# A change to a kernel

A Trainium2 kernel in raw Bass. Each change is traced through the code before it is run; then its result is given, and at the end why.

## The inputs

From the reference program:

~~~python
kernel_name = 'mk_adaln_d1_jaxref_r4_3fa73c'
~~~

The reference program's inputs, by name, type and shape:

~~~text
L0_attn_h_t: float32 [4, 1024, 256]
L0_attn_W_DQ: float32 [256, 32]
L0_attn_b_DQ: float32 [32]
L0_attn_W_UQ: float32 [32, 1024]
L0_attn_b_UQ: float32 [1024]
L0_attn_W_DKV: float32 [256, 32]
L0_attn_b_DKV: float32 [32]
L0_attn_W_UK: float32 [32, 1024]
L0_attn_b_UK: float32 [1024]
L0_attn_W_UV: float32 [32, 1024]
L0_attn_b_UV: float32 [1024]
L0_attn_W_QR: float32 [32, 256]
L0_attn_b_QR: float32 [256]
L0_attn_W_KR: float32 [256, 32]
L0_attn_b_KR: float32 [32]
L0_attn_W_O: float32 [1024, 256]
L0_attn_b_O: float32 [256]
L0_ffn_router_w: float32 [8, 256]
L0_ffn_w1: float32 [8, 256, 1024]
L0_ffn_b1: float32 [8, 1024]
L0_ffn_w2: float32 [8, 1024, 256]
L0_ffn_b2: float32 [8, 256]
L0_c: float32 [4, 256]
L0_wmod: float32 [256, 1536]
~~~

## The kernel

This version passes the check below. Parts that the changes do not touch are left out, as marked.

~~~python
from contextlib import ExitStack
import numpy as np
import concourse.bass as bass
from concourse import mybir
fp32 = mybir.dt.float32
fp16 = mybir.dt.float16
bf16 = mybir.dt.bfloat16
i32 = mybir.dt.int32
u32 = mybir.dt.uint32
ALU = mybir.AluOpType
ACT = mybir.ActivationFunctionType
AX = mybir.AxisListType
P = 128
B, S, D = 4, 1024, 256
H, DK, DC, DR = 8, 128, 32, 32
E, F = 8, 1024
N = B * S
CAP = -(-3 * N // (2 * E))
KD = D // P
ST = S // P
NT = N // P
SLOTS = E * CAP
ET = CAP // P
FT = F // P
HALF = 512
LR = DC + DR
QROWS = 3 * DC + 2
SCALE = float(DK + DR) ** -0.5
# ... lines 29 to 41 stand in the diff
            return ctx.enter_context(nc.semaphore(name))
        def sb(scope, name, shape, dt=fp32):
            return scope.enter_context(nc.sbuf_tensor(name, shape, dt))
        def ps(scope, name, shape, dt=fp32):
            return scope.enter_context(nc.psum_tensor(name, shape, dt))
        ident = sb(ctx, "ident", [P, P])
# ... lines 48 to 50 left out
        mod = sb(ctx, "mod", [P, B, 4, D])
        GA, SB_, CB, GB = range(4)
# ... lines 53 to 55 left out
        b1T = cols[:, 0:64].rearrange("p (e f) -> p e f", e=E)
        rwT = cols[:, 64:80].rearrange("p (e k) -> p k e", e=E)
        rev = sb(ctx, "rev", [P, E])
        first_slot = sb(ctx, "first_slot", [P, E])
# ... lines 60 to 66 stand in the diff
        def wait_apart(eng, *waits):
            waits = [(sm, value if isinstance(value, int) else eng.compute_val(value)) for sm, value in waits]
            eng.wait_ge(const_v, 1)
            for sm, value in waits:
                eng.wait_ge(sm, value)
        inner = ExitStack()
        KA = sb(inner, "KA", [P, N], fp16)
# ... lines 74 to 76 left out
        VV = sb(inner, "VV", [P, NT, VP], fp16)
        GQ = sb(inner, "GQ", [QROWS, H, P], fp16)
        mz = sb(inner, "mz", [P, ST, LR + 1], fp16)
        one = ExitStack()
# ... lines 81 to 92 left out
        iota_i = sb(one, "iota_i", [P, 2 * E + 1], i32)
        silc = sb(one, "silc", [P, B, KD])
        silrep = sb(one, "silrep", [P, B, KD, P])
        bvrep = sb(one, "bvrep", [P, H, P])
        onesrow = sb(one, "onesrow", [1, P])
        shiftT = sb(one, "shiftT", [P, 4, B])
# ... lines 99 to 105 stand in the diff
        rstd = sb(one, "rstd", [P, ST])
        xn = sb(one, "xn", [P, ST, D])
        hT = sb(one, "hT", [P, KD, S])
# ... lines 109 to 121 left out
        const_p = sem("const_p")
# ... lines 123 to 143 left out
        with nc.Block() as block:
            @block.sync
            def _(sp):
                def load(dst, src, sm):
                    sp.dma_start(dst, src).then_inc(sm, 16)
# ... lines 149 to 158 left out
                for r in range(2):
                    row = b_UQ.rearrange("(a n) -> a n", a=1)
# ... lines 161 to 164 left out
                load_x(1)
                load(wo[:], W_O.rearrange("(h d) n -> d h n", d=DK), wo_in)
                load(bo[:], b_O.rearrange("(a n) -> a n", a=1), wo_in)
# ... lines 168 to 177 stand in the diff
                def load(dst, src, sm):
                    ac.dma_start(dst, src).then_inc(sm, 16)
                load(rows[80:88, :], c.rearrange("b (k p) -> (b k) p", p=P), rows_in)
# ... lines 181 to 205 left out
                for b in range(B):
# ... lines 207 to 212 left out
                    nc.scalar.activation(CQ[0:3 * DC, b * S:(b + 1) * S], q_ps[0:3 * DC, :], ACT.Identity,
                                         bias=bq[:]).then_inc(hi_done, 1)
# ... lines 215 to 217 left out
            def _(pool):
                nc.gpsimd.memset(ident[:], 0.0).then_inc(const_p, 1)
                nc.gpsimd.memset(ident16[:], 0.0).then_inc(const_p, 1)
                nc.gpsimd.memset(upto16[:], 1.0).then_inc(const_p, 1)
                pool.wait_ge(const_p, 3)
                for m in (ident, ident16):
                    nc.gpsimd.affine_select(out=m[:], in_=m[:], compare_op=ALU.not_equal, fill=1.0, base=0,
                                            pattern=[[-1, P]], channel_multiplier=1).then_inc(const_p, 1)
# ... lines 226 to 232 stand in the diff
                for n, (dst, value) in enumerate(fills):
                    pool.wait_ge(const_p, 9 + n)
                    nc.gpsimd.memset(dst, value).then_inc(const_p, 1)
                pool.wait_ge(const_p, 15)
                pool.wait_ge(const_v, 2)
                for b in range(B):
                    pool.wait_ge(ln_var, b + 1)
                    nc.gpsimd.tensor_tensor(rstd[:], vare[:], minus_half[:], ALU.pow).then_inc(ln_rstd, 1)
            @block.vector
# ... lines 242 to 247 stand in the diff
                        nc.vector.bn_stats(stats[:, t, :], xs[:, b * ST + t, :]).then_inc(ln_v, 1)
                    v.wait_ge(ln_v, b * (2 * ST) + ST)
                    for t in range(ST):
                        nc.vector.bn_aggr(mv[:, t, :], stats[:, t, :]).then_inc(ln_v, 1)
                    v.wait_ge(ln_v, (b + 1) * (2 * ST))
                    nc.vector.tensor_scalar(vare[:], mv[:, :, 1], EPS, None, ALU.add).then_inc(ln_var, 1)
# ... lines 254 to 341 left out
                def turn(b):
                    for g in range(2):
                        te.wait_ge(ln_xn, b * ST + 4 * g + 4)
                        for k in range(KD):
                            n = 4 * b + 2 * g + k
                            if n >= 2:
                                te.wait_ge(hT_ready, n - 1)
                            for t in range(4):
                                last = nc.tensor.transpose(t_ps[n % 2][:, t * P:(t + 1) * P],
                                                           xn[:, 4 * g + t, k * P:(k + 1) * P], ident[:])
                            last.then_inc(xT_ready, 1)
# ... lines 353 to 435 left out
        projb = latents.enter_context(nc.sbuf_tensor("projb", [P, B, KD, D], fp32, side="right"))
        o_n = latents.enter_context(nc.sbuf_tensor("o_n", [P, NT, D], fp32, side="right"))
# ... lines 438 to 494 left out
        with nc.Block() as block:
# ... lines 496 to 607 left out
                def prepare(b):
                    nc.gpsimd.tensor_tensor(projb[:, b, :, :], proj[:],
                                            mod[:, b, GA, :].unsqueeze(1).broadcast_to([P, KD, D]), ALU.mult).then_inc(scaled, 1)
                    if b:
                        pool.wait_ge(biased, b)
                    nc.gpsimd.tensor_tensor(gbias[:], attn_bias[:], mod[:, b, GA, :], ALU.mult).then_inc(gbias_done, 1)
                    pool.wait_ge(gbias_done, b + 1)
                    nc.gpsimd.tensor_tensor(x1[:, b * ST:(b + 1) * ST, :], x1[:, b * ST:(b + 1) * ST, :],
                                            gbias[:].unsqueeze(1).broadcast_to([P, ST, D]), ALU.add).then_inc(biased, 1)
# ... lines 617 to 638 left out
            def _(v):
# ... lines 640 to 667 left out
                for p, k in slots():
# ... lines 669 to 681 left out
                        query_low(p + 3, 0)
                    if k == 0 and is_head(p + 2):
# ... lines 684 to 692 stand in the diff
        var3 = sb(three, "var3", [P, NT])
        rstd3 = sb(three, "rstd3", [P, NT])
# ... lines 695 to 703 left out
        pos = sb(three, "pos", [P, ST])
        start_of = sb(three, "start_of", [P, ST])
        kept = sb(three, "kept", [P, ST])
# ... lines 707 to 713 stand in the diff
        tr_ps = [ps(three, f"tr_ps{n}", [P, KD, P]) for n in range(2)]
        lp_ps = [ps(three, f"lp_ps{n}", [P, 2, ST, E]) for n in range(2)]
# ... lines 716 to 718 left out
        x1_done = sem("x1_done")
# ... lines 720 to 724 left out
        divided = sem("divided")
        modulated = sem("modulated")
        turned = sem("turned")
        turned_out = sem("turned_out")
        logits = sem("logits")
# ... lines 730 to 738 stand in the diff
        def rounds():
            for g in range(NG + 3):
                for j in range(GROUP):
                    yield g, j, GROUP * g + j
# ... lines 743 to 748 stand in the diff
                    ac.wait_ge(o_turned, n + 1)
                    if n >= 2:
                        ac.wait_ge(projected, n - 1)
                    nc.scalar.activation(stage[:, n % 2, :, :], oT_ps[n % 2][:], ACT.Copy).then_inc(staged, 1)
# ... lines 753 to 759 stand in the diff
                        ac.wait_ge(logits, n - 1)
                    nc.scalar.activation(hsT[:, n % 2, :, :], tr_ps[n % 2][:], ACT.Copy).then_inc(turned_out, 1)
                def exponentials(b):
                    ac.wait_ge(route, b * NROUTE + R_BELOW)
# ... lines 764 to 769 stand in the diff
                    if 0 <= n - SCALE_LAG < NT:
                        divide(n - SCALE_LAG)
                    if 0 <= n - TURN_LAG < NT:
# ... lines 773 to 778 stand in the diff
                    at = slice(g * GROUP, (g + 1) * GROUP)
                    pool.wait_ge(var3_done, g + 1)
# ... lines 781 to 789 stand in the diff
                        pool.wait_ge(modulated, n + ST)
# ... lines 791 to 796 stand in the diff
                    if 0 <= n - SCALE_LAG < NT:
# ... lines 798 to 806 stand in the diff
                def residual(n):
                    v.wait_ge(projected, n + 1)
                    V.tensor_tensor(x1[:, n, :], a_ps[n % 2][:, 0:D], x1[:, n, :], ALU.add).then_inc(x1_done, 1)
                def spread(n):
                    v.wait_ge(x1_done, n + 1)
                    V.bn_stats(st3[:, n, :], x1[:, n, :]).then_inc(stat3, 1)
                def moments(n):
                    v.wait_ge(stat3, n + 1)
                    V.bn_aggr(mv3[:, n, :], st3[:, n, :]).then_inc(mean3, 1)
                def variances(g):
                    at = slice(g * GROUP, (g + 1) * GROUP)
                    v.wait_ge(mean3, (g + 1) * GROUP)
# ... lines 819 to 825 stand in the diff
                rev_w = rev[:].unsqueeze(1).broadcast_to([P, ST, E])
                first_w = first_slot[:].unsqueeze(1).broadcast_to([P, ST, E])
                def choose(b):
                    lg_ps = lp_ps[b % 2][:, 0, :, :]
                    at = b * NROUTE
# ... lines 831 to 848 left out
                def place(b):
                    at = b * NROUTE + 7
                    tiles = slice(b * ST, (b + 1) * ST)
# ... lines 852 to 855 left out
                    V.tensor_reduce(pos[:], picked[:], AX.X, ALU.add).then_inc(route, 1)
                    v.wait_ge(route, at + 2)
                    if b:
                        V.tensor_tensor(earlier[:], earlier[:], seen[:], ALU.add).then_inc(route, 1)
                    else:
# ... lines 861 to 880 stand in the diff
                    if 0 < n <= NT:
                        moments(n - 1)
# ... lines 883 to 886 left out
                        spread(n)
                    if j == 1 and routed_at(g) is not None:
# ... lines 889 to 894 stand in the diff
                def turn_heads(n):
                    if n >= 2:
                        te.wait_ge(staged, n - 1)
                    for k in range(KD):
                        last = nc.tensor.transpose(oT_ps[n % 2][:, k, :], o_n[:, n, k * P:(k + 1) * P], ident[:])
                    last.then_inc(o_turned, 1)
                def project(n):
# ... lines 902 to 904 left out
                    for a in range(KD):
                        last = mm(a_ps[n % 2][:, 0:D], stage[:, n % 2, a, :], projb[:, n // ST, a, :], start=a == 0, stop=a == KD - 1)
                    last.then_inc(projected, 1)
                def turn(n):
                    te.wait_ge(modulated, n + 1)
                    if n >= 2:
                        te.wait_ge(turned_out, n - 1)
                    for k in range(KD):
                        last = nc.tensor.transpose(tr_ps[n % 2][:, k, :], hs[:, n, k * P:(k + 1) * P], ident[:])
                    last.then_inc(turned, 1)
# ... lines 915 to 934 left out
                for g, j, n in rounds():
# ... lines 936 to 941 left out
                    if 0 <= n - TURN_LAG < NT:
                        turn(n - TURN_LAG)
                    if j == 2 and routed_at(g) is not None:
# ... lines 945 to 1192 stand in the diff
def kernel(**inputs):
    import concourse.bacc as bacc
# ... lines 1195 to 1205 left out
~~~

## The check

Each version is built for the chip and then run in the instruction-level simulator with its race detector on. The run must end, and the outputs must be finite and agree with the reference within bounds. A version can fail by a data race, a semaphore race, a deadlock, NaN or inf, wrong values, a read of memory that it has not written, or a refusal by the build. The simulator fills memory that was never written with NaN and refuses most reads of bytes that still belong to an earlier tile.

## Change 1, to the kernel above

~~~diff
--- before.py
+++ after.py
@@ -29,13 +29,17 @@
 EPS = 1e-5
 VC = 2 * DC + 1
 VP = 2 * DC + 2
+ROW = D + 4
+NOBODY = 1 << 20
 QRING = 3
 def adaln_block(nc, h_t, W_DQ, b_DQ, W_UQ, b_UQ, W_DKV, b_DKV, W_UK, b_UK, W_UV, b_UV, W_QR, b_QR,
                 W_KR, b_KR, W_O, b_O, router_w, w1, b1, w2, b2, c, wmod, out):
     x_tiles = h_t.rearrange("b (t p) d -> p (b t) d", p=P)
     out_tiles = out.rearrange("b (t p) d -> p (b t) d", p=P)
-    xbuf = nc.dram_tensor("xbuf", [SLOTS + P, D], fp32).ap()
-    ybuf = nc.dram_tensor("ybuf", [SLOTS, D], fp32).ap()
+    xbuf = nc.dram_tensor("xbuf", [SLOTS + P, ROW], fp32).ap()
+    tbuf = nc.dram_tensor("tbuf", [N, 2 * D], fp32).ap()
+    tbuf_tiles = tbuf.rearrange("(t p) d -> p t d", p=P)
+    out_rows = out.rearrange("b s d -> (b s) d")
     ctx = ExitStack()
     with ctx:
         def sem(name):
@@ -60,7 +64,6 @@
         trash = sb(ctx, "trash", [P, 1])
         minus_half = sb(ctx, "minus_half", [P, ST])
         x1 = sb(ctx, "x1", [P, NT, D])
-        slot_of = sb(ctx, "slot_of", [P, NT], u32)
         gate_of = sb(ctx, "gate_of", [P, NT])
         zeroed = sem("zeroed")
         const_v = sem("const_v")
@@ -99,7 +102,7 @@
         uqT = sb(one, "uqT", [P, H, P])
         ukvT = sb(one, "ukvT", [P, H, 2 * DC])
         G = sb(one, "G", [QROWS, H, P])
-        zeros = sb(one, "zeros", [P, 7 * D])
+        zeros = sb(one, "zeros", [P, 7, ROW])
         stats = sb(one, "stats", [P, ST, 6])
         mv = sb(one, "mv", [P, ST, 2])
         vare = sb(one, "vare", [P, ST])
@@ -168,10 +171,10 @@
                 load(wm[:, :, 2 * D:6 * D], wm_k[:, :, 2 * D:6 * D], gates_in)
                 load_x(2)
                 load_x(3)
-                sp.wait_ge(const_v, 1)
+                sp.wait_ge(const_v, 3)
                 for n in range((SLOTS + P) // (7 * P)):
                     sp.dma_start(xbuf[n * 7 * P:(n + 1) * 7 * P, :].rearrange("(p r) d -> p (r d)", p=P),
-                                 zeros[:]).then_inc(zeroed, 16)
+                                 zeros[:].rearrange("p r d -> p (r d)")).then_inc(zeroed, 16)
                 sp.wait_ge(zeroed, 16 * ((SLOTS + P) // (7 * P)))
             @block.scalar
             def _(ac):
@@ -226,7 +229,7 @@
                 nc.gpsimd.affine_select(out=upto16[:], in_=upto16[:], compare_op=ALU.is_ge, fill=0.0, base=0,
                                         pattern=[[1, P]], channel_multiplier=-1).then_inc(const_p, 1)
                 nc.gpsimd.iota(iota_i[:, 0:E], pattern=[[-1, E]], base=E, channel_multiplier=0).then_inc(const_p, 1)
-                nc.gpsimd.iota(iota_i[:, E:2 * E], pattern=[[CAP, E]], base=0, channel_multiplier=0).then_inc(const_p, 1)
+                nc.gpsimd.iota(iota_i[:, E:2 * E], pattern=[[CAP, E]], base=-1, channel_multiplier=0).then_inc(const_p, 1)
                 nc.gpsimd.iota(iota_i[:, 2 * E:2 * E + 1], pattern=[[0, 1]], base=SLOTS, channel_multiplier=1).then_inc(const_p, 1)
                 fills = ((ones16[:], 1.0), (onesrow[:], 1.0), (mz[:], 0.0), (VV[:, :, 2 * DC:VP], 1.0),
                          (KB[LR:LR + 1, :], -1.0), (CQ[3 * DC:QROWS, :], 1.0))
@@ -242,6 +245,8 @@
             def _(v):
                 nc.vector.memset(zeros[:], 0.0).then_inc(const_v, 1)
                 nc.vector.memset(minus_half[:], -0.5).then_inc(const_v, 1)
+                v.wait_ge(const_v, 2)
+                nc.vector.memset(zeros[:].bitcast(i32)[:, :, D:D + 1], NOBODY).then_inc(const_v, 1)
                 def spread(b):
                     v.wait_ge(x_in[b], 16)
                     for t in range(ST):
@@ -684,9 +689,25 @@
                         query_low(p + 2, 1)
                 add_halves(HEADS - 1)
         inner.close()
+        four = ExitStack()
+        w1f = sb(four, "w1f", [P, KD, F])
+        w2f = sb(four, "w2f", [P, FT, D])
+        w1h = sb(four, "w1h", [P, 2, KD, F], fp16)
+        w1l = sb(four, "w1l", [P, 2, KD, F], fp16)
+        w2h = sb(four, "w2h", [P, 2, FT, D], fp16)
+        w2l = sb(four, "w2l", [P, 2, FT, D], fp16)
+        w1_e = w1.rearrange("e (k p) f -> e p k f", p=P)
+        w2_e = w2.rearrange("e (f p) d -> e p f d", p=P)
+        w_in = sem("w_in")
+        w_high = sem("w_high")
+        w_low = sem("w_low")
+        tokens_out = sem("tokens_out")
+        gates_out = sem("gates_out")
+        scattered = sem("scattered")
         three = ExitStack()
         stage = sb(three, "stage", [P, 2, KD, P])
-        hs = sb(three, "hs", [P, NT, D])
+        hs = sb(three, "hs", [P, NT, ROW])
+        gb_row = sb(three, "gb_row", [P, 2, ST, D])
         hsT = sb(three, "hsT", [P, 2, KD, P])
         st3 = sb(three, "st3", [P, NT, 6])
         mv3 = sb(three, "mv3", [P, NT, 2])
@@ -707,7 +728,6 @@
         slot_f = sb(three, "slot_f", [P, ST])
         moved = sb(three, "moved", [P, ST])
         total = sb(three, "total", [P, ST])
-        recip = sb(three, "recip", [P, ST])
         to_slot = sb(three, "to_slot", [P, NT], u32)
         oT_ps = [ps(three, f"oT_ps{n}", [P, KD, P]) for n in range(2)]
         a_ps = [ps(three, f"a_ps{n}", [P, HALF]) for n in range(2)]
@@ -730,9 +750,10 @@
         exps3 = sem("exps3")
         route = sem("route")
         pos_ready = sem("pos_ready")
-        scattered = sem("scattered")
-        NROUTE = 20
-        R_BELOW, R_ONEHOT, R_TOTAL, R_SLOTS = 2, 5, 15, 18
+        numbered = sem("numbered")
+        weighted = sem("weighted")
+        NROUTE = 17
+        R_BELOW, R_ONEHOT, R_TOTAL, R_GATE, R_SLOTS = 2, 5, 14, 16, 17
         GROUP = 4
         NG = NT // GROUP
         SCALE_LAG, TURN_LAG, SCATTER_LAG = 6, 8, 20
@@ -743,6 +764,24 @@
         def routed_at(g):
             return g // 2 - 2 if g % 2 == 0 and g >= 4 else None
         with nc.Block() as block:
+            @block.sync
+            def _(sp):
+                sp.dma_start(w1f[:], w1_e[0]).then_inc(w_in, 16)
+                sp.dma_start(w2f[:], w2_e[0]).then_inc(w_in, 16)
+                for b in range(B):
+                    tiles = slice(b * ST, (b + 1) * ST)
+                    sp.wait_ge(x1_done, (b + 1) * ST)
+                    sp.dma_start(out_tiles[:, tiles, :], x1[:, tiles, :]).then_inc(tokens_out, 16)
+                    sp.dma_start(tbuf_tiles[:, tiles, 0:D], x1[:, tiles, :]).then_inc(tokens_out, 16)
+                    if b:
+                        sp.wait_ge(weighted, b * ST)
+                        sp.dma_start(tbuf_tiles[:, (b - 1) * ST:b * ST, D:2 * D], gb_row[:, (b - 1) % 2, :, :]).then_inc(gates_out, 16)
+                sp.wait_ge(weighted, B * ST)
+                sp.dma_start(tbuf_tiles[:, (B - 1) * ST:B * ST, D:2 * D], gb_row[:, (B - 1) % 2, :, :]).then_inc(gates_out, 16)
+                sp.wait_ge(w_high, 2)
+                sp.wait_ge(w_low, 2)
+                sp.dma_start(w1f[:], w1_e[1]).then_inc(w_in, 16)
+                sp.dma_start(w2f[:], w2_e[1]).then_inc(w_in, 16)
             @block.scalar
             def _(ac):
                 def stage_heads(n):
@@ -753,7 +792,7 @@
                 def divide(n):
                     ac.wait_ge(rstd3_done, n // GROUP + 1)
                     ac.wait_ge(centred, n + 1)
-                    nc.scalar.activation(hs[:, n, :], hs[:, n, :], ACT.Copy, scale=rstd3[:, n:n + 1]).then_inc(divided, 1)
+                    nc.scalar.activation(hs[:, n, 0:D], hs[:, n, 0:D], ACT.Copy, scale=rstd3[:, n:n + 1]).then_inc(divided, 1)
                 def take_turned(n):
                     ac.wait_ge(turned, n + 1)
                     if n >= 2:
@@ -764,6 +803,13 @@
                     if b:
                         ac.wait_ge(route, (b - 1) * NROUTE + R_TOTAL)
                     nc.scalar.activation(ex[:], below[:], ACT.Exp).then_inc(exps3, 1)
+                def weight(n):
+                    b = n // ST
+                    ac.wait_ge(route, b * NROUTE + R_GATE)
+                    if b >= 2:
+                        ac.wait_ge(gates_out, 16 * (b - 1))
+                    nc.scalar.activation(gb_row[:, b % 2, n % ST, :], mod[:, b, GB, :], ACT.Copy,
+                                         scale=gate_of[:, n:n + 1]).then_inc(weighted, 1)
                 for g, j, n in rounds():
                     if n < NT:
                         stage_heads(n)
@@ -773,6 +819,13 @@
                         take_turned(n - TURN_LAG)
                     if j == 1 and routed_at(g) is not None:
                         exponentials(routed_at(g))
+                    if n - SCATTER_LAG >= 0:
+                        weight(n - SCATTER_LAG)
+                for n in range(NT + 3 * GROUP - SCATTER_LAG, NT):
+                    weight(n)
+                ac.wait_ge(w_in, 32)
+                nc.scalar.activation(w1h[:, 0], w1f[:], ACT.Copy).then_inc(w_high, 1)
+                nc.scalar.activation(w2h[:, 0], w2f[:], ACT.Copy).then_inc(w_high, 1)
             @block.gpsimd
             def _(pool):
                 def power(g):
@@ -781,9 +834,10 @@
                     nc.gpsimd.tensor_tensor(rstd3[:, at], var3[:, at], minus_half[:, 0:GROUP], ALU.pow).then_inc(rstd3_done, 1)
                 def modulate(n):
                     pool.wait_ge(divided, n + 1)
-                    nc.gpsimd.tensor_tensor(hs[:, n, :], hs[:, n, :], mod[:, n // ST, SB_, :], ALU.add).then_inc(modulated, 1)
+                    nc.gpsimd.tensor_tensor(hs[:, n, 0:D], hs[:, n, 0:D], mod[:, n // ST, SB_, :], ALU.add).then_inc(modulated, 1)
                 def scatter(n):
                     if n == 0:
+                        pool.wait_ge(numbered, 1)
                         pool.wait_ge(zeroed, 16 * ((SLOTS + P) // (7 * P)))
                     if n % ST == 0:
                         pool.wait_ge(route, n // ST * NROUTE + R_SLOTS)
@@ -791,6 +845,7 @@
                     nc.gpsimd.indirect_dma_start(
                         out=xbuf, out_offset=bass.IndirectOffsetOnAxis(ap=to_slot[:, n:n + 1], axis=0),
                         in_=hs[:, n, :], in_offset=None).then_inc(scattered, 16)
+                nc.gpsimd.iota(hs[:].bitcast(i32)[:, :, D], pattern=[[P, NT]], base=0, channel_multiplier=1).then_inc(numbered, 1)
                 for g, j, n in rounds():
                     if j == 0 and 0 < g <= NG:
                         power(g - 1)
@@ -798,9 +853,8 @@
                         modulate(n - SCALE_LAG)
                     if 0 <= n - SCATTER_LAG:
                         scatter(n - SCATTER_LAG)
-                for n in range(NG * GROUP + 3 * GROUP - SCATTER_LAG, NT):
+                for n in range(NT + 3 * GROUP - SCATTER_LAG, NT):
                     scatter(n)
-                pool.wait_ge(scattered, 16 * NT)
             @block.vector
             def _(v):
                 V = nc.vector
@@ -819,7 +873,7 @@
                     V.tensor_scalar(var3[:, at], mv3[:, at, 1], EPS, None, ALU.add).then_inc(var3_done, 1)
                 def centre(n):
                     v.wait_ge(mean3, n + 1)
-                    V.scalar_tensor_tensor(hs[:, n, :], x1[:, n, :], mv3[:, n, 0:1], mod[:, n // ST, CB, :],
+                    V.scalar_tensor_tensor(hs[:, n, 0:D], x1[:, n, :], mv3[:, n, 0:1], mod[:, n // ST, CB, :],
                                            ALU.subtract, ALU.mult).then_inc(centred, 1)
                 def wide(ap):
                     return ap.unsqueeze(2).broadcast_to([P, ST, E])
@@ -861,20 +915,15 @@
                         V.tensor_copy(earlier[:], seen[:]).then_inc(route, 1)
                     v.wait_ge(route, at + 3)
                     V.tensor_scalar(kept[:], pos[:], float(CAP), None, ALU.is_le).then_inc(route, 1)
-                    V.tensor_scalar(moved[:], pos[:], float(CAP), -1.0, ALU.min, ALU.add).then_inc(route, 1)
-                    v.wait_ge(route, at + 6)
-                    V.tensor_tensor(slot_f[:], moved[:], start_of[:], ALU.add).then_inc(route, 1)
+                    V.tensor_tensor(slot_f[:], pos[:], start_of[:], ALU.add).then_inc(route, 1)
                     v.wait_ge(exps3, b + 1)
                     V.tensor_reduce(total[:], ex[:], AX.X, ALU.add).then_inc(route, 1)
+                    v.wait_ge(route, at + 6)
+                    V.scalar_tensor_tensor(moved[:], slot_f[:], trash[:], kept[:], ALU.subtract, ALU.mult).then_inc(route, 1)
                     v.wait_ge(route, at + 7)
-                    V.scalar_tensor_tensor(moved[:], slot_f[:], trash[:], kept[:], ALU.subtract, ALU.mult).then_inc(route, 1)
-                    V.tensor_copy(slot_of[:, tiles], slot_f[:]).then_inc(route, 1)
-                    v.wait_ge(route, at + 9)
+                    V.reciprocal(gate_of[:, tiles], total[:]).then_inc(route, 1)
+                    v.wait_ge(route, at + 8)
                     V.tensor_scalar(to_slot[:, tiles], moved[:], trash[:], None, ALU.add).then_inc(route, 1)
-                    v.wait_ge(route, at + 8)
-                    V.reciprocal(recip[:], total[:]).then_inc(route, 1)
-                    v.wait_ge(route, at + 12)
-                    V.tensor_tensor(gate_of[:, tiles], recip[:], kept[:], ALU.mult).then_inc(route, 1)
                 for g, j, n in rounds():
                     if n < NT:
                         residual(n)
@@ -889,6 +938,10 @@
                         choose(routed_at(g))
                     if j == 3 and routed_at(g) is not None:
                         place(routed_at(g))
+                v.wait_ge(w_high, 1)
+                V.tensor_tensor(w1l[:, 0], w1f[:], w1h[:, 0], ALU.subtract).then_inc(w_low, 1)
+                v.wait_ge(w_high, 2)
+                V.tensor_tensor(w2l[:, 0], w2f[:], w2h[:, 0], ALU.subtract).then_inc(w_low, 1)
             @block.tensor
             def _(te):
                 mm = nc.tensor.matmul
@@ -945,248 +998,227 @@
                         positions(routed_at(g))
         three.close()
         latents.close()
-        four = ExitStack()
-        w1f = sb(four, "w1f", [P, 2, KD, F])
-        w2f = sb(four, "w2f", [P, 2, FT, D])
-        w1h = sb(four, "w1h", [P, 2, KD, F], fp16)
-        w1l = sb(four, "w1l", [P, 2, KD, F], fp16)
-        w2h = sb(four, "w2h", [P, 2, FT, D], fp16)
-        w2l = sb(four, "w2l", [P, 2, FT, D], fp16)
         b2w = sb(four, "b2w", [P, 2, D])
-        b1c = sb(four, "b1c", [P, 2, FT])
-        xb = sb(four, "xb", [P, 2, ET, D])
+        xb = sb(four, "xb", [P, 2, ET, ROW])
         xh = sb(four, "xh", [P, 2, KD * CAP], fp16)
         xl = sb(four, "xl", [P, 2, KD * CAP], fp16)
-        act_f = sb(four, "act_f", [P, 2, CAP])
+        act_f = sb(four, "act_f", [P, 3, CAP])
         act_h = sb(four, "act_h", [P, FT, CAP], fp16)
         act_l = sb(four, "act_l", [P, FT, CAP], fp16)
-        yo = sb(four, "yo", [P, 2, ET, D])
+        tb = sb(four, "tb", [P, ET, 2 * D])
+        yo = sb(four, "yo", [P, ET, D])
         NW = CAP // 2
+        TURNS = KD * ET // 4
         xt_ps = [ps(four, f"xt_ps{n}", [P, HALF]) for n in range(2)]
         g_ps4 = [ps(four, f"g_ps{n}", [P, 2, HALF]) for n in range(2)]
         y_ps = [ps(four, f"y_ps{n}", [P, HALF]) for n in range(2)]
-        w_in = [sem(f"w_in{n}") for n in range(2)]
-        b2_in = [sem(f"b2_in{n}") for n in range(2)]
-        split_w = sem("split_w")
-        split_v = sem("split_v")
+        b2_in = sem("b2_in")
+        xb_in = sem("xb_in")
         xt_ready = sem("xt_ready")
         xh_done = sem("xh_done")
         xl_done = sem("xl_done")
         up_ready = sem("up_ready")
         gelu_done = sem("gelu_done")
-        act_split = sem("act_split")
+        act_high = sem("act_high")
+        act_low = sem("act_low")
         y_ready = sem("y_ready")
-        y_out = sem("y_out")
-        y_stored = sem("y_stored")
-        w1_e = w1.rearrange("e (k p) f -> e p k f", p=P)
-        w2_e = w2.rearrange("e (f p) d -> e p f d", p=P)
+        y_based = sem("y_based")
+        y_gated = sem("y_gated")
+        y_whole = sem("y_whole")
+        gathered = sem("gathered")
+        returned = sem("returned")
+        tb_clear = sem("tb_clear")
         xb_e = xbuf[0:SLOTS, :].rearrange("(e s p) d -> e p s d", p=P, s=ET)
-        yb_e = ybuf.rearrange("(e s p) d -> e p s d", p=P, s=ET)
-        R3, E8, S6 = (0, 1, 2), tuple(range(FT)), tuple(range(ET))
-        def past(t, u, events, k):
-            return 2 * len(events) * t + ((u + 1) * len(events) + events.index(k) + 1)
-        def experts(body, eng):
-            with eng.Fori(0, E // 2 - 1) as t:
-                for u in range(2):
-                    body(t, u, True)
-            body(E // 2 - 1, 0, True)
-            body(E // 2 - 1, 1, False)
         with nc.Block() as block:
             @block.sync
             def _(sp):
-                def load(e, u):
-                    one_e = lambda a: (a[bass.ds(e, 1)] if not isinstance(e, int) else a[e:e + 1]).rearrange("a p k f -> p (a k) f")
-                    sp.dma_start(xb[:, u, :, :], one_e(xb_e)).then_inc(w_in[u], 16)
-                    sp.dma_start(w1f[:, u, :, :], one_e(w1_e)).then_inc(w_in[u], 16)
-                    sp.dma_start(w2f[:, u, :, :], one_e(w2_e)).then_inc(w_in[u], 16)
-                def load_b2(e, u):
-                    row = b2[bass.ds(e, 1), :] if not isinstance(e, int) else b2[e:e + 1, :]
-                    sp.dma_start(b2w[:, u, :], row.broadcast_to([P, D])).then_inc(b2_in[u], 16)
-                def store(t, u):
-                    e = 2 * t + u
-                    sp.wait_ge(y_out, past(t, u, S6, 5))
-                    dst = (yb_e[bass.ds(e, 1)] if not isinstance(e, int) else yb_e[e:e + 1]).rearrange("a p k f -> p (a k) f")
-                    sp.dma_start(dst, yo[:, u, :, :]).then_inc(y_stored, 16)
-                sp.sem_inc(y_stored, 1)
-                for u in range(2):
-                    load(u, u)
-                    load_b2(u, u)
-                with sp.Fori(0, E // 2 - 1) as t:
-                    for u in range(2):
-                        wait_apart(sp, (split_w, past(t, u, R3, 2)))
-                        sp.wait_ge(split_v, past(t, u, (0, 1), 1))
-                        sp.wait_ge(xt_ready, past(t, u, R3, 2))
-                        load(2 * t + 2 + u, u)
-                        store(t, u)
-                        load_b2(2 * t + 2 + u, u)
-                for u in range(2):
-                    store(E // 2 - 1, u)
-                sp.wait_ge(y_stored, 16 * E + 1)
+                def rows_of(e):
+                    if e >= 2:
+                        sp.wait_ge(xt_ready, TURNS * (e - 1))
+                        sp.wait_ge(returned, 16 * ET * (e - 1))
+                    sp.dma_start(xb[:, e % 2, :, :], xb_e[e]).then_inc(xb_in, 16)
+                def offset_of(e):
+                    if e >= 2:
+                        sp.wait_ge(y_based, ET * (e - 1))
+                    sp.dma_start(b2w[:, e % 2, :], b2[e:e + 1, :].broadcast_to([P, D])).then_inc(b2_in, 16)
+                def weights_of(e):
+                    sp.wait_ge(w_high, 2 * e)
+                    sp.wait_ge(w_low, 2 * e)
+                    sp.dma_start(w1f[:], w1_e[e]).then_inc(w_in, 16)
+                    sp.dma_start(w2f[:], w2_e[e]).then_inc(w_in, 16)
+                sp.wait_ge(scattered, 16 * NT)
+                for e in range(E):
+                    rows_of(e)
+                    offset_of(e)
+                    if e >= 1 and e + 1 < E:
+                        weights_of(e + 1)
+                sp.wait_ge(returned, 16 * ET * E)
             @block.gpsimd
             def _(pool):
-                def split(t, u):
-                    t_, u_ = (t, u) if u < 2 else (t + 1, u - 2)
-                    wait_apart(pool, (y_ready, past(t, u - 2, S6, 5)), (w_in[u % 2], 48 * (t_ + 1)))
-                    nc.gpsimd.tensor_scalar(w1h[:, u % 2], w1f[:, u % 2], 1.0, 1.0, ALU.mult, ALU.mult).then_inc(split_w, 1)
-                    nc.gpsimd.tensor_scalar(w2h[:, u % 2], w2f[:, u % 2], 1.0, 1.0, ALU.mult, ALU.mult).then_inc(split_w, 1)
-                    pool.wait_ge(split_w, past(t, u, R3, 1))
-                    nc.gpsimd.tensor_tensor(w2l[:, u % 2], w2f[:, u % 2], w2h[:, u % 2], ALU.subtract).then_inc(split_w, 1)
-                pool.sem_inc(split_w, 3)
-                split(0, 0)
-                def body(t, u, more):
-                    if more:
-                        split(t, u + 1)
-                experts(body, pool)
+                def who(e, s):
+                    return xb[:, e % 2, s, D:D + 1].bitcast(u32)
+                def fetch(e, s):
+                    if e:
+                        pool.wait_ge(y_whole, ET * (e - 1) + s + 1)
+                    nc.gpsimd.indirect_dma_start(
+                        out=tb[:, s, :], out_offset=None, in_=tbuf,
+                        in_offset=bass.IndirectOffsetOnAxis(ap=who(e, s), axis=0),
+                        bounds_check=N - 1, oob_is_err=False).then_inc(gathered, 16)
+                def send(e, s):
+                    pool.wait_ge(y_whole, ET * e + s + 1)
+                    nc.gpsimd.indirect_dma_start(
+                        out=out_rows, out_offset=bass.IndirectOffsetOnAxis(ap=who(e, s), axis=0),
+                        in_=yo[:, s, :], in_offset=None,
+                        bounds_check=N - 1, oob_is_err=False).then_inc(returned, 16)
+                nc.gpsimd.memset(tb[:], 0.0).then_inc(tb_clear, 1)
+                pool.wait_ge(tb_clear, 1)
+                pool.wait_ge(tokens_out, 16 * 2 * B)
+                pool.wait_ge(gates_out, 16 * B)
+                for e in range(E):
+                    pool.wait_ge(xb_in, 16 * (e + 1))
+                    for s in range(ET):
+                        fetch(e, s)
+                    for s in range(ET):
+                        send(e, s)
             @block.scalar
             def _(ac):
-                def rows_high(t, u):
-                    for r in R3:
-                        ac.wait_ge(xt_ready, past(t, u, R3, r))
-                        nc.scalar.activation(xh[:, u % 2, r * HALF:(r + 1) * HALF], xt_ps[r % 2][:], ACT.Copy).then_inc(xh_done, 1)
-                def body(t, u, more):
-                    for f in E8:
-                        ac.wait_ge(up_ready, past(t, u, E8, f))
-                        if f == 0:
-                            ac.wait_ge(split_v, past(t, u, (0, 1), 1))
-                        pu, pf = (u, f - 2) if f >= 2 else (u - 1, f + 6)
-                        ac.wait_ge(act_split, past(t, pu, tuple(range(2 * FT)), 2 * pf + 1))
-                        nc.scalar.activation(act_f[:, f % 2, :].rearrange("p (n c) -> p n c", n=2), g_ps4[f % 2][:, :, 0:NW],
-                                             ACT.Gelu, bias=b1c[:, u, f:f + 1]).then_inc(gelu_done, 1)
-                    if more:
-                        rows_high(t, u + 1)
-                for sm, n in ((xh_done, 3), (gelu_done, FT)):
-                    ac.sem_inc(sm, n)
-                rows_high(0, 0)
-                experts(body, ac)
+                def rows_high(e, r):
+                    ac.wait_ge(xt_ready, TURNS * e + r + 1)
+                    nc.scalar.activation(xh[:, e % 2, r * HALF:(r + 1) * HALF], xt_ps[(TURNS * e + r) % 2][:],
+                                         ACT.Copy).then_inc(xh_done, 1)
+                def gelu(e, f):
+                    i = FT * e + f
+                    ac.wait_ge(up_ready, i + 1)
+                    if i >= 3:
+                        ac.wait_ge(act_low, i - 2)
+                        ac.wait_ge(act_high, i - 2)
+                    nc.scalar.activation(act_f[:, i % 3, :].rearrange("p (n c) -> p n c", n=2), g_ps4[i % 2][:, :, 0:NW],
+                                         ACT.Gelu, bias=b1T[:, e, f:f + 1]).then_inc(gelu_done, 1)
+                def high(e, f):
+                    i = FT * e + f
+                    if e:
+                        ac.wait_ge(y_ready, ET * e)
+                    ac.wait_ge(gelu_done, i + 1)
+                    nc.scalar.activation(act_h[:, f, :], act_f[:, i % 3, :], ACT.Copy).then_inc(act_high, 1)
+                def weights_high(e, which):
+                    if which == 0:
+                        ac.wait_ge(w_in, 32 * (e + 1))
+                    h, w = ((w1h, w1f), (w2h, w2f))[which]
+                    nc.scalar.activation(h[:, e % 2], w[:], ACT.Copy).then_inc(w_high, 1)
+                for r in range(TURNS):
+                    rows_high(0, r)
+                gelu(0, 0)
+                for e in range(E):
+                    high(e, 0)
+                    for f in range(1, FT):
+                        gelu(e, f)
+                        high(e, f)
+                        if f in (3, 5) and e + 1 < E:
+                            weights_high(e + 1, (3, 5).index(f))
+                    if e + 1 < E:
+                        for r in range(TURNS):
+                            rows_high(e + 1, r)
+                        gelu(e + 1, 0)
             @block.vector
             def _(v):
-                def prepare(t, u):
-                    t_, u_ = (t, u) if u < 2 else (t + 1, u - 2)
-                    e = 2 * t + u
-                    v.wait_ge(split_w, past(t, u, R3, 0))
-                    nc.vector.tensor_tensor(w1l[:, u % 2], w1f[:, u % 2], w1h[:, u % 2], ALU.subtract).then_inc(split_v, 1)
-                    v.wait_ge(gelu_done, past(t, u - 2, E8, 7))
-                    src = b1T[:, bass.ds(e, 1), :] if not isinstance(e, int) else b1T[:, e:e + 1, :]
-                    nc.vector.tensor_copy(b1c[:, u % 2, :], src.rearrange("p a f -> p (a f)")).then_inc(split_v, 1)
-                def rows_low(t, u):
-                    for r in R3:
-                        v.wait_ge(xh_done, past(t, u, R3, r))
-                        at = slice(r * HALF, (r + 1) * HALF)
-                        nc.vector.tensor_tensor(xl[:, u % 2, at], xt_ps[r % 2][:], xh[:, u % 2, at], ALU.subtract).then_inc(xl_done, 1)
-                def body(t, u, more):
-                    steps = tuple(range(2 * FT))
-                    for f in E8:
-                        v.wait_ge(gelu_done, past(t, u, E8, f))
-                        nc.vector.tensor_copy(act_h[:, f, :], act_f[:, f % 2, :]).then_inc(act_split, 1)
-                        v.wait_ge(act_split, past(t, u, steps, 2 * f))
-                        nc.vector.tensor_tensor(act_l[:, f, :], act_f[:, f % 2, :], act_h[:, f, :], ALU.subtract).then_inc(act_split, 1)
-                    if more:
-                        rows_low(t, u + 1)
-                        prepare(t, u + 1)
-                    v.wait_ge(b2_in[u], 16 * (t + 1))
-                    v.wait_ge(y_stored, 32 * t + 1)
-                    for s in S6:
-                        v.wait_ge(y_ready, past(t, u, S6, s))
-                        nc.vector.tensor_tensor(yo[:, u, s, :], y_ps[s % 2][:, 0:D], b2w[:, u, :], ALU.add).then_inc(y_out, 1)
-                for sm, n in ((split_v, 2), (xl_done, 3), (act_split, 2 * FT), (y_out, ET)):
-                    v.sem_inc(sm, n)
-                rows_low(0, 0)
-                prepare(0, 0)
-                experts(body, v)
+                V = nc.vector
+                def rows_low(e, r):
+                    at = slice(r * HALF, (r + 1) * HALF)
+                    v.wait_ge(xh_done, TURNS * e + r + 1)
+                    V.tensor_tensor(xl[:, e % 2, at], xt_ps[(TURNS * e + r) % 2][:], xh[:, e % 2, at],
+                                    ALU.subtract).then_inc(xl_done, 1)
+                def low(e, f):
+                    i = FT * e + f
+                    v.wait_ge(act_high, i + 1)
+                    V.tensor_tensor(act_l[:, f, :], act_f[:, i % 3, :], act_h[:, f, :], ALU.subtract).then_inc(act_low, 1)
+                def weights_low(e, which):
+                    v.wait_ge(w_high, 2 * e + which + 1)
+                    h, w, l = ((w1h, w1f, w1l), (w2h, w2f, w2l))[which]
+                    V.tensor_tensor(l[:, e % 2], w[:], h[:, e % 2], ALU.subtract).then_inc(w_low, 1)
+                def base(e, s):
+                    i = ET * e + s
+                    if s == 0:
+                        v.wait_ge(b2_in, 16 * (e + 1))
+                    if e:
+                        v.wait_ge(returned, 16 * (i - ET + 1))
+                    v.wait_ge(y_ready, i + 1)
+                    V.tensor_tensor(yo[:, s, :], y_ps[s % 2][:, 0:D], b2w[:, e % 2, :], ALU.add).then_inc(y_based, 1)
+                def gate(e, s):
+                    i = ET * e + s
+                    if s == 0:
+                        v.wait_ge(gathered, 16 * ET * (e + 1))
+                    v.wait_ge(y_based, i + 1)
+                    V.tensor_tensor(yo[:, s, :], yo[:, s, :], tb[:, s, D:2 * D], ALU.mult).then_inc(y_gated, 1)
+                def whole(e, s):
+                    i = ET * e + s
+                    v.wait_ge(y_gated, i + 1)
+                    V.tensor_tensor(yo[:, s, :], yo[:, s, :], tb[:, s, 0:D], ALU.add).then_inc(y_whole, 1)
+                for r in range(TURNS):
+                    rows_low(0, r)
+                for e in range(E):
+                    for f in range(FT):
+                        low(e, f)
+                        if f in (4, 6) and e + 1 < E:
+                            weights_low(e + 1, (4, 6).index(f))
+                    if e + 1 < E:
+                        for r in range(TURNS):
+                            rows_low(e + 1, r)
+                    for s in range(ET):
+                        base(e, s)
+                        gate(e, s)
+                        whole(e, s)
             @block.tensor
             def _(te):
                 mm = nc.tensor.matmul
-                def turn(t, u):
-                    t_, u_ = (t, u) if u < 2 else (t + 1, u - 2)
-                    te.wait_ge(w_in[u % 2], 48 * (t_ + 1))
-                    for r in R3:
-                        pu, pr = (u, r - 2) if r >= 2 else (u - 1, r + 1 if r else 2)
-                        te.wait_ge(xl_done, past(t, u, R3, r - 2) if r >= 2 else past(t, u - 1, R3, 2))
+                def turn(e):
+                    te.wait_ge(xb_in, 16 * (e + 1))
+                    for r in range(TURNS):
+                        i = TURNS * e + r
+                        if i >= 2:
+                            te.wait_ge(xl_done, i - 1)
                         for n in range(4 * r, 4 * r + 4):
                             k, s = n // ET, n % ET
-                            last = nc.tensor.transpose(xt_ps[r % 2][:, (n % 4) * P:(n % 4 + 1) * P],
-                                                       xb[:, u % 2, s, k * P:(k + 1) * P], ident[:])
+                            last = nc.tensor.transpose(xt_ps[i % 2][:, (n % 4) * P:(n % 4 + 1) * P],
+                                                       xb[:, e % 2, s, k * P:(k + 1) * P], ident[:])
                         last.then_inc(xt_ready, 1)
-                def body(t, u, more):
-                    te.wait_ge(xl_done, past(t, u, R3, 2))
-                    te.wait_ge(split_w, past(t, u, R3, 2))
-                    te.wait_ge(split_v, past(t, u, (0, 1), 0))
-                    for f in E8:
-                        pu, pf = (u, f - 2) if f >= 2 else (u - 1, f + 6)
-                        te.wait_ge(gelu_done, past(t, pu, E8, pf))
-                        for w, x, i in ((w1h, xh, 0), (w1h, xl, 1), (w1l, xh, 2)):
-                            for k in range(KD):
-                                for n in range(2):
-                                    last = mm(g_ps4[f % 2][:, n, 0:NW], w[:, u, k, f * P:(f + 1) * P],
-                                              x[:, u, k * CAP + n * NW:k * CAP + (n + 1) * NW],
-                                              start=i == 0 and k == 0, stop=i == 2 and k == KD - 1)
-                        last.then_inc(up_ready, 1)
-                    if more:
-                        turn(t, u + 1)
-                    for s in S6:
-                        te.wait_ge(y_out, past(t, u, S6, s - 2) if s >= 2 else past(t, u - 1, S6, s + 4))
-                        for f in E8:
-                            if s == 0:
-                                te.wait_ge(act_split, past(t, u, tuple(range(2 * FT)), 2 * f + 1))
-                            for x, w, i in ((act_h, w2h, 0), (act_h, w2l, 1), (act_l, w2h, 2)):
-                                last = mm(y_ps[s % 2][:, 0:D], x[:, f, s * P:(s + 1) * P], w[:, u, f, :],
-                                          start=i == 0 and f == 0, stop=i == 2 and f == FT - 1)
-                        last.then_inc(y_ready, 1)
-                for sm, n in ((xt_ready, 3), (up_ready, FT), (y_ready, ET)):
-                    te.sem_inc(sm, n)
-                turn(0, 0)
-                experts(body, te)
+                def up(e, f):
+                    u, i = e % 2, FT * e + f
+                    if f == 0:
+                        te.wait_ge(xl_done, TURNS * (e + 1))
+                        te.wait_ge(w_low, 2 * e + 1)
+                    if i >= 2:
+                        te.wait_ge(gelu_done, i - 1)
+                    for w, x, c in ((w1h, xh, 0), (w1h, xl, 1), (w1l, xh, 2)):
+                        for k in range(KD):
+                            for n in range(2):
+                                last = mm(g_ps4[i % 2][:, n, 0:NW], w[:, u, k, f * P:(f + 1) * P],
+                                          x[:, u, k * CAP + n * NW:k * CAP + (n + 1) * NW],
+                                          start=c == 0 and k == 0, stop=c == 2 and k == KD - 1)
+                    last.then_inc(up_ready, 1)
+                def down(e, s):
+                    u, i = e % 2, ET * e + s
+                    if s == 0:
+                        te.wait_ge(w_low, 2 * e + 2)
+                    if i >= 2:
+                        te.wait_ge(y_based, i - 1)
+                    for f in range(FT):
+                        if s == 0:
+                            te.wait_ge(act_low, FT * e + f + 1)
+                        for x, w, c in ((act_h, w2h, 0), (act_h, w2l, 1), (act_l, w2h, 2)):
+                            last = mm(y_ps[s % 2][:, 0:D], x[:, f, s * P:(s + 1) * P], w[:, u, f, :],
+                                      start=c == 0 and f == 0, stop=c == 2 and f == FT - 1)
+                    last.then_inc(y_ready, 1)
+                turn(0)
+                up(0, 0)
+                for e in range(E):
+                    for f in range(1, FT):
+                        up(e, f)
+                    if e + 1 < E:
+                        turn(e + 1)
+                        up(e + 1, 0)
+                    for s in range(ET):
+                        down(e, s)
         four.close()
-        five = ExitStack()
-        yg = sb(five, "yg", [P, 2, ST, D])
-        from_slot = sb(five, "from_slot", [P, 2, ST], u32)
-        gate = sb(five, "gate", [P, 2, ST])
-        picked_s = sem("picked_s")
-        gathered = [sem(f"gathered{n}") for n in range(2)]
-        gated = sem("gated")
-        stored = [sem(f"stored{n}") for n in range(2)]
-        with nc.Block() as block:
-            @block.gpsimd
-            def _(pool):
-                with pool.Fori(0, B // 2) as t:
-                    for u in range(2):
-                        wait_apart(pool, (picked_s, 4 * t + 2 * u + 2), (stored[u], 16 * t + 1))
-                        for n in range(ST):
-                            nc.gpsimd.indirect_dma_start(
-                                out=yg[:, u, n, :], out_offset=None, in_=ybuf,
-                                in_offset=bass.IndirectOffsetOnAxis(ap=from_slot[:, u, n:n + 1], axis=0)).then_inc(gathered[u], 16)
-            @block.vector
-            def _(v):
-                def pick(t, u):
-                    at = bass.ds((2 * t + u) * ST, ST)
-                    nc.vector.tensor_copy(from_slot[:, u, :], slot_of[:, at]).then_inc(picked_s, 1)
-                    nc.vector.tensor_copy(gate[:, u, :], gate_of[:, at]).then_inc(picked_s, 1)
-                with v.Fori(0, B // 2) as t:
-                    for u in range(2):
-                        pick(t, u)
-                    for u in range(2):
-                        v.wait_ge(gathered[u], 16 * ST * (t + 1))
-                        v.wait_ge(picked_s, 4 * t + 4)
-                        for n in range(ST):
-                            b = 2 * t + u
-                            nc.vector.scalar_tensor_tensor(yg[:, u, n, :], yg[:, u, n, :], gate[:, u, n:n + 1],
-                                                           mod[:, bass.ds(b, 1), GB, :].rearrange("p a d -> p (a d)"),
-                                                           ALU.mult, ALU.mult).then_inc(gated, 1)
-                            v.wait_ge(gated, 4 * ST * t + (2 * ST * u + 2 * n + 1))
-                            nc.vector.tensor_tensor(yg[:, u, n, :], yg[:, u, n, :],
-                                                    x1[:, bass.ds(b * ST + n, 1), :].rearrange("p a d -> p (a d)"),
-                                                    ALU.add).then_inc(gated, 1)
-            @block.sync
-            def _(sp):
-                for u in range(2):
-                    sp.sem_inc(stored[u], 1)
-                with sp.Fori(0, B // 2) as t:
-                    for u in range(2):
-                        sp.wait_ge(gated, 4 * ST * t + 2 * ST * (u + 1))
-                        sp.dma_start(out_tiles[:, bass.ds((2 * t + u) * ST, ST), :], yg[:, u, :, :]).then_inc(stored[u], 16)
-                for u in range(2):
-                    sp.wait_ge(stored[u], 16 * (B // 2) + 1)
-        five.close()
 NAMES = ["L0_attn_" + n for n in ("h_t", "W_DQ", "b_DQ", "W_UQ", "b_UQ", "W_DKV", "b_DKV", "W_UK", "b_UK", "W_UV",
                                   "b_UV", "W_QR", "b_QR", "W_KR", "b_KR", "W_O", "b_O")]
 NAMES += ["L0_ffn_router_w", "L0_ffn_w1", "L0_ffn_b1", "L0_ffn_w2", "L0_ffn_b2", "L0_c", "L0_wmod"]
~~~

### Trace

1. Hunks in order.
 - Constants: ROW = 260, NOBODY = 1048576; xbuf widens to ROW; ybuf gives way to tbuf [4096, 512]; out_rows is added.
 - slot_of goes; zeros becomes [P, 7, 260]; const_v gains a third increment; the iota base becomes -1.
 - `four` opens before `three` with the weights; hs becomes [P, 32, 260]; gb_row is new; recip goes.
 - Route counts: NROUTE 17, R_TOTAL 14, R_GATE 16, R_SLOTS 17.
 - Third block: a sync program, `weight` on ScalarE, the iota into hs, and the first weight split. Pool loses `pool.wait_ge(scattered, 16 * NT)`.
 - Expert block: unrolled, one semaphore per stream, tb/yo, gather from tbuf and scatter into out. The fifth block goes.

2. Zero fill. The memset of zeros makes const_v 1 and minus_half makes it 2; `v.wait_ge(const_v, 2)` precedes the NOBODY memset, which makes it 3, and sync waits for 3. 6272 / 896 = 7 transfers cover 6272 rows. Every column of zeros is written, columns 257 to 259 included.

3. Route arithmetic. The old text has nine increments from `kept` on, and 20 - 7 - 9 = 4 before it, so pos is at+3 and earlier is at+4. New: kept at+5, slot_f at+6, total at+7, moved at+8, gate_of at+9, to_slot at+10. With at = 17b + 7 these give R_TOTAL 14, R_GATE 16, R_SLOTS 17. Can slot_f read start_of too early? All increments before pos lie under `v.wait_ge(route, at + 3)`. The slot is pos + 768e - 1, the old number for a kept token. The lines that make start_of are left out.

4. Progress of `weight`. weight(0) is issued in ScalarE's round n = 20. place(0) is in round 19 and needs exponentials(0) from round 17, earlier on the same ScalarE queue. weight(16) wants gates_out 16; that transfer needs x1_done 16 and weighted 8. The loop ends at n = 43 with weight(23), and the tail range starts at 32 + 12 - 20 = 24. No cycle appears.

5. Who writes hs before the scatter? centre: `hs[:, n, 0:D]`. divide: `hs[:, n, 0:D]`. modulate: `hs[:, n, 0:D]`. The iota: `hs[:].bitcast(i32)[:, :, D]`, column 256 only. The scatter: `in_=hs[:, n, :]`, all 260 columns. Columns 257, 258 and 259 of each of the 32 tiles are therefore read, 12 bytes per row. Is there a fill of them? The printed hunks add no memset on hs, and hs was [P, NT, D] before, with no such columns. The unprinted lines between hunks are common to both versions, and a write among them would have to take the whole row of `hs` to reach these columns; likely none does. So the first scatter, n = 0 in round 20, reads bytes this tile never received. They are NaN if untouched, or data of tensors from the closed `inner`. The zero fill of xbuf does not help, since the read is from SBUF.

6. Does anything later consume those columns? turn reads `k * P:(k + 1) * P`, that is 0 to 255, and `who` reads column 256. The values are only carried SBUF to DRAM to xb. No output would be NaN from them, but the source read itself is of unwritten bytes on every schedule.

7. gates_out. Transfer 0 goes after x1_done 16 and weighted 8; transfer 1 after x1_done 24 and weighted 16. Nothing waits for transfer 0 before issuing 1, and weight(8..15) have no wait on gates_out. ScalarE then waits for gates_out 16. The Trainium skill's DMA page says up to 16 engines add their ones independently, and that two DMAs in flight on one semaphore can fill a count before the first has landed. A mixture of the two can meet 16. A semaphore race is possible here unless the detector orders one queue's transfers.

8. xb_in has the same form: rows_of(0) and rows_of(1) go out with no wait between them and TensorE waits for 16. b2_in and returned likewise (`returned, 16 * (i - ET + 1)` with six sends open). w_in is exact: the next pair waits for w_high and w_low. gathered is exact at 96(e+1), since fetch(e+1, 0) needs y_whole.

9. Reuse after three.close(), in bytes from the start of `three`: stage 0 to 2048, hs to 35328, gb_row to 51712. New tensors: b2w to 2048, xb to 14528, xh to 20672, xl to 26816, act_f to 36032, act_h to 48320, act_l to 60608, tb to 72896. The early memset of tb misses hs and gb_row. act_f and act_h overlap gb_row; ScalarE has seen gates_out only up to 32, so transfers 2 and 3 reach its writes only through sync's queue order before the xb load. That is a dependence on completion order in one queue.

10. Experts, e = 0: turn(0) three banks' worth, up(0,0), then up(0,1..7), turn(1), up(1,0), down(0,0..5). ScalarE splits weights 1 at f = 3 and 5 with w_in 64, issued in the third block. e = 1: weights_of(2) waits for w_high 4 and w_low 4, both made during e = 0. e = 2: rows_of(2) wants returned 96, from sends whose y_whole are made at the end of e = 0. e = 7: no further turn; sync waits for returned 768. For the weights of parity e, ScalarE's high(e+1, 0) waits for y_ready 6(e+1) before they are overwritten. The order is live and the buffers are held.

11. Output and indices. Pool waits for tokens_out 128 and gates_out 64, both totals, before gathering or scattering. Index 1048576 exceeds N - 1 and is skipped by bounds_check; tb was zeroed, so skipped rows are finite. PSUM is 2 + 4 + 2 = 8 banks. The third block's SBUF total cannot be formed exactly, because early tensors are left out; the visible large parts (about 52 KiB permanent, 48, 55, 40) stay under 208 KiB.

12. Weighing. The arithmetic, the expert schedule and the output ordering hold. The unwritten columns 257 to 259 of hs are read by the first scatter on every schedule, ahead of the expert block. The shared DMA semaphores are possible races, and depend on how queue completion is modelled. The forecast is a refused read of unwritten or stale bytes at `in_=hs[:, n, :]`, with a semaphore race next; a pass remains possible if a plain copy of such bytes is tolerated.

Verdict before the run: it reads memory that it has not written, or goes out of bounds (chance of passing: 36 in 100).

### Result

The version read memory that it had not written, or went out of bounds.

~~~text
RuntimeError: Attempt to read data for sbuf tensor hs (id: 74) accessed memory that's potentially conflicting with
  - prob (line 48, 
~~~

## Trying a fix

Step 5 found it: the source row of the scatter includes columns 257 to 259 of `hs`, which nothing writes. The message names `hs (id: 74)` as the tensor read and `prob (line 48,` before it is cut, likely the earlier owner of those bytes.

~~~diff
--- before.py
+++ after.py
@@ -838,5 +838,5 @@
                 def scatter(n):
                     if n == 0:
-                        pool.wait_ge(numbered, 1)
+                        pool.wait_ge(numbered, 2)
                         pool.wait_ge(zeroed, 16 * ((SLOTS + P) // (7 * P)))
                     if n % ST == 0:
@@ -846,4 +846,5 @@
                         out=xbuf, out_offset=bass.IndirectOffsetOnAxis(ap=to_slot[:, n:n + 1], axis=0),
                         in_=hs[:, n, :], in_offset=None).then_inc(scattered, 16)
+                nc.gpsimd.memset(hs[:, :, D + 1:ROW], 0.0).then_inc(numbered, 1)
                 nc.gpsimd.iota(hs[:].bitcast(i32)[:, :, D], pattern=[[P, NT]], base=0, channel_multiplier=1).then_inc(numbered, 1)
                 for g, j, n in rounds():
~~~

The memset fills the three pad columns of all 32 tiles, and the first scatter waits for both `numbered` increments, so all 260 columns are written. The fills touch disjoint columns and need no order between them; no space is added. The main risk is a semaphore race that the first fault hid: `gates_out`, `xb_in`, `b2_in` and `returned` are each waited on at partial counts while later transfers may be in flight. Chance of passing: 36 in 100.

The patched version failed with a semaphore race.

~~~text
SemaphoreRace: Activation (I-12792) waits for semaphore $157 gates_out >= 16, which can be met by SP (I-12459) (incremented it to 16) and also by SP (I-12464) (incremented it to 32): on hardware the wait may pass after either.
~~~

### A second try, on top of the first

The first fault is gone and one that it hid now shows, as step 7 expected. ScalarE's `gates_out` wait for 16 can be met by SP's first transfer (to 16) or its second (to 32): transfer 1 needs only `x1_done` and `weighted`, neither after that wait nor after transfer 0's landing. Steps 8 and 9 name the siblings. `xb_in` and `b2_in` count transfers 0 and 1 together, and `base` counts single sends while six are open. A repair needs every uncounted increment ordered after the wait or after the counted ones. Parity semaphores give that for the three two-slot streams; for `returned`, one wait at s == 0 for all 96 * e does. Sync also waits for both last `gates_out` transfers before the loads that let `act_f` and `act_h` reuse `gb_row`.

~~~diff
--- before.py
+++ after.py
@@ -703,5 +703,5 @@
         w_low = sem("w_low")
         tokens_out = sem("tokens_out")
-        gates_out = sem("gates_out")
+        gates_out = [sem(f"gates_out{n}") for n in range(2)]
         scattered = sem("scattered")
         three = ExitStack()
@@ -776,7 +776,7 @@
                     if b:
                         sp.wait_ge(weighted, b * ST)
-                        sp.dma_start(tbuf_tiles[:, (b - 1) * ST:b * ST, D:2 * D], gb_row[:, (b - 1) % 2, :, :]).then_inc(gates_out, 16)
+                        sp.dma_start(tbuf_tiles[:, (b - 1) * ST:b * ST, D:2 * D], gb_row[:, (b - 1) % 2, :, :]).then_inc(gates_out[(b - 1) % 2], 16)
                 sp.wait_ge(weighted, B * ST)
-                sp.dma_start(tbuf_tiles[:, (B - 1) * ST:B * ST, D:2 * D], gb_row[:, (B - 1) % 2, :, :]).then_inc(gates_out, 16)
+                sp.dma_start(tbuf_tiles[:, (B - 1) * ST:B * ST, D:2 * D], gb_row[:, (B - 1) % 2, :, :]).then_inc(gates_out[(B - 1) % 2], 16)
                 sp.wait_ge(w_high, 2)
                 sp.wait_ge(w_low, 2)
@@ -808,5 +808,5 @@
                     ac.wait_ge(route, b * NROUTE + R_GATE)
                     if b >= 2:
-                        ac.wait_ge(gates_out, 16 * (b - 1))
+                        ac.wait_ge(gates_out[b % 2], 16 * (b // 2))
                     nc.scalar.activation(gb_row[:, b % 2, n % ST, :], mod[:, b, GB, :], ACT.Copy,
                                          scale=gate_of[:, n:n + 1]).then_inc(weighted, 1)
@@ -1014,6 +1014,6 @@
         g_ps4 = [ps(four, f"g_ps{n}", [P, 2, HALF]) for n in range(2)]
         y_ps = [ps(four, f"y_ps{n}", [P, HALF]) for n in range(2)]
-        b2_in = sem("b2_in")
-        xb_in = sem("xb_in")
+        b2_in = [sem(f"b2_in{n}") for n in range(2)]
+        xb_in = [sem(f"xb_in{n}") for n in range(2)]
         xt_ready = sem("xt_ready")
         xh_done = sem("xh_done")
@@ -1038,9 +1038,9 @@
                         sp.wait_ge(xt_ready, TURNS * (e - 1))
                         sp.wait_ge(returned, 16 * ET * (e - 1))
-                    sp.dma_start(xb[:, e % 2, :, :], xb_e[e]).then_inc(xb_in, 16)
+                    sp.dma_start(xb[:, e % 2, :, :], xb_e[e]).then_inc(xb_in[e % 2], 16)
                 def offset_of(e):
                     if e >= 2:
                         sp.wait_ge(y_based, ET * (e - 1))
-                    sp.dma_start(b2w[:, e % 2, :], b2[e:e + 1, :].broadcast_to([P, D])).then_inc(b2_in, 16)
+                    sp.dma_start(b2w[:, e % 2, :], b2[e:e + 1, :].broadcast_to([P, D])).then_inc(b2_in[e % 2], 16)
                 def weights_of(e):
                     sp.wait_ge(w_high, 2 * e)
@@ -1048,4 +1048,6 @@
                     sp.dma_start(w1f[:], w1_e[e]).then_inc(w_in, 16)
                     sp.dma_start(w2f[:], w2_e[e]).then_inc(w_in, 16)
+                for n in range(2):
+                    sp.wait_ge(gates_out[n], 16 * (B // 2))
                 sp.wait_ge(scattered, 16 * NT)
                 for e in range(E):
@@ -1075,7 +1077,8 @@
                 pool.wait_ge(tb_clear, 1)
                 pool.wait_ge(tokens_out, 16 * 2 * B)
-                pool.wait_ge(gates_out, 16 * B)
+                for n in range(2):
+                    pool.wait_ge(gates_out[n], 16 * (B // 2))
                 for e in range(E):
-                    pool.wait_ge(xb_in, 16 * (e + 1))
+                    pool.wait_ge(xb_in[e % 2], 16 * (e // 2 + 1))
                     for s in range(ET):
                         fetch(e, s)
@@ -1140,7 +1143,7 @@
                     i = ET * e + s
                     if s == 0:
-                        v.wait_ge(b2_in, 16 * (e + 1))
-                    if e:
-                        v.wait_ge(returned, 16 * (i - ET + 1))
+                        v.wait_ge(b2_in[e % 2], 16 * (e // 2 + 1))
+                    if e and s == 0:
+                        v.wait_ge(returned, 16 * ET * e)
                     v.wait_ge(y_ready, i + 1)
                     V.tensor_tensor(yo[:, s, :], y_ps[s % 2][:, 0:D], b2w[:, e % 2, :], ALU.add).then_inc(y_based, 1)
@@ -1173,5 +1176,5 @@
                 mm = nc.tensor.matmul
                 def turn(e):
-                    te.wait_ge(xb_in, 16 * (e + 1))
+                    te.wait_ge(xb_in[e % 2], 16 * (e // 2 + 1))
                     for r in range(TURNS):
                         i = TURNS * e + r
~~~

The next transfer on each parity is issued only after its slot's readers have passed their waits. Sends of expert e follow `base(e, 0)`, which has seen all earlier ones, so sync's wait for 96 * (e - 1) is ordered too. `gathered` and `w_in` already hold. No cycle arises, and three semaphores are added. The risks left are a race in the reuse of bytes from `three` around `tb`, an indirect transfer that the detector treats broadly, or wrong values. Chance of passing: 72 in 100.

The patched version passed the check.

The pass confirms that filling columns 257 to 259 and splitting `gates_out`, `xb_in` and `b2_in` by parity meet the check; the patched version was not run on a chip. The patch cures both faults. It gives up some overlap: `base(e, 0)` now waits for all six sends of the expert before, where one semaphore per `s` would also order them. No run tested that wait, or sync's `gates_out` waits, alone.

## Why change 1 failed

The check refuses most reads of bytes that still belong to an earlier tensor, even if the values are never used. Before the change `hs` was `[P, NT, D]`, and `centre`, `divide` and `modulate` wrote all of the row that the scatter sent.

The second fault has its own rule. For a wait for at least a count, an increment that the wait did not count is safe when it is ordered after the wait, or after the increments that it counted. Packets of one DMA may be spread over engines, and nothing is ordered across engines, so issue order on one queue does not give that order. The old expert block kept to the rule: it had `w_in` and `b2_in` per slot, and reissued into a slot only once the slot's readers had passed their waits. The change put one count over the two slots of `gates_out`, of `xb_in` and of `b2_in`, and one over the six sends of an expert in `returned`.

On a chip the stale words would only travel to `xbuf` and `xb`. The transposes take columns 0 to 255 and `who` takes column 256, so by the code these words reach no output, and for this fault only the checker objects.

The trace in hindsight. The forecast was right, and so was its order: step 5 decided the first result, and step 7 the race that showed next. The recounts hold: `NROUTE` 17, 12 bytes per row, 51712 bytes to the end of `gb_row`, `returned` 768.

Step 7 left open whether the detector orders one queue's transfers; the second run shows that it does not for `gates_out`. No run reported the counts of step 8, which the last try mended together with that one. By step 9's own offsets `act_l`, which begins at 48320, overlaps `gb_row` too, and the step leaves it out. The overlap with `gb_row` in step 9 rests on an assumed stack layout and was never reported; the patched version makes sync wait for `gates_out` there all the same. Its pass shows that the build accepted step 11's space total and that nothing in step 3's reading of `start_of` failed the check.

To carry over. When a change pads a tile's row and a DMA then sends the whole row, list the columns that each writer covers, and check that every padding column, used later or not, is written before that read. When one DMA semaphore counts transfers of several slots, whether merged or new, check that each increment beyond a wait's count is ordered after that wait or after the increments it counted.
